# Software-pipeline reschedule of the fused tower kernel: the last expert block, its finish and the output store move one round later, with new instruction orders on all engines

A Trainium2 kernel in raw Bass, reviewed for correctness before it was run.

## The reference

~~~python
import numpy as np
import jax
import jax.numpy as jnp
def _softmax(x, axis=-1):
    return jax.nn.softmax(x, axis=axis)
def _gelu(x):
    return jax.nn.gelu(x, approximate=True)
def _silu(x):
    return jax.nn.silu(x)
def _sigmoid(x):
    return jax.nn.sigmoid(x)
def _layernorm(x, axis=-1, eps=1e-05):
    m = jnp.mean(x, axis=axis, keepdims=True)
    v = jnp.var(x, axis=axis, keepdims=True)
    return (x - m) / jnp.sqrt(v + eps)
def _scatter_add(tgt, idx, src, axis=0):
    return tgt.at[idx].add(src)
def _segment_sum(src, seg, n):
    return jax.ops.segment_sum(src, seg, n)
kernel_name = 'mk_lm_tower_d1_tok_ids512_r4_b547d7'
def setup_inputs(seed: int=0):
    np.random.seed(seed)
    _w = jnp.asarray
    def _rec_inputs():
        import jax
        import jax.numpy as jnp
        _rk = jax.random.key(seed)
        x = jax.random.randint(jax.random.fold_in(_rk, 1), (32, 512), 0, 125, jnp.int32)
        return x
    x = _rec_inputs()
    def _L0_tok_setup():
        import jax, jax.numpy as jnp
        import numpy as np
        QMAX = 127.0
        CTX = 2
        def fake_quant(w):
            scale = jnp.max(jnp.abs(w)) / QMAX
            wq = jnp.round(w / scale) * scale
            return w + jax.lax.stop_gradient(wq - w)
        key = jax.random.key(seed)
        k1, k2, k3 = jax.random.split(key, 3)
        y = jax.random.randint(k1, (64, 512), 0, 125, dtype=jnp.int64)
        emb_weight = jax.random.normal(k2, (125, 128), dtype=jnp.float32)
        conv_weight = jax.random.normal(k3, (128, 1, 2), dtype=jnp.float32)
        return {'y': y, 'emb_weight': emb_weight, 'conv_weight': conv_weight}
    _L0_tok_all = _L0_tok_setup()
    _L0_tok_in = {k: v for k, v in _L0_tok_all.items() if k in ('emb_weight', 'conv_weight')}
    del _L0_tok_all
    def _L0_attn_setup():
        import jax, jax.numpy as jnp
        import numpy as np
        B, S, D = (8, 512, 128)
        key = jax.random.key(seed)
        k1, k2 = jax.random.split(key)
        lstm_out = jax.random.normal(k1, (B, S, D), dtype=jnp.float32)
        limit = float(np.sqrt(6.0 / (D + D)))
        attention_weights = jax.random.uniform(k2, (D, D), dtype=jnp.float32, minval=-limit, maxval=limit)
        return {'lstm_out': lstm_out, 'attention_weights': attention_weights}
    _L0_attn_all = _L0_attn_setup()
    _L0_attn_in = {k: v for k, v in _L0_attn_all.items() if k in ('attention_weights',)}
    del _L0_attn_all
    def _L0_ffn_setup():
        import jax, jax.numpy as jnp
        import numpy as np
        B, C, IN_LEN, OUT_LEN, E, TOP_K, N_I = (1, 2048, 128, 128, 8, 2, 16)
        key = jax.random.key(seed)
        ks = jax.random.split(key, 8)
        w = lambda k, shape, sc=0.02: jax.random.normal(k, shape, dtype=jnp.float32) * sc
        return {'x': jax.random.normal(ks[0], (B, C, IN_LEN), dtype=jnp.float32), 'Ins_tk': jax.random.normal(ks[1], (B, N_I, OUT_LEN), dtype=jnp.float32), 'gate_w': w(ks[2], (IN_LEN, E)), 'expert_w': w(ks[3], (E, IN_LEN, OUT_LEN)), 'expert_b': jnp.zeros((E, OUT_LEN), dtype=jnp.float32), 'gamma_w': w(ks[4], (E, OUT_LEN)), 'beta_w': w(ks[5], (E, OUT_LEN, OUT_LEN)), 'rmod_w': w(ks[6], (OUT_LEN, E))}
    _L0_ffn_all = _L0_ffn_setup()
    _L0_ffn_in = {k: v for k, v in _L0_ffn_all.items() if k in ('Ins_tk', 'gate_w', 'expert_w', 'expert_b', 'gamma_w', 'beta_w', 'rmod_w')}
    del _L0_ffn_all
    return {'x': x, 'L0_tok_emb_weight': _L0_tok_in['emb_weight'], 'L0_tok_conv_weight': _L0_tok_in['conv_weight'], 'L0_attn_attention_weights': _L0_attn_in['attention_weights'], 'L0_ffn_Ins_tk': _L0_ffn_in['Ins_tk'], 'L0_ffn_gate_w': _L0_ffn_in['gate_w'], 'L0_ffn_expert_w': _L0_ffn_in['expert_w'], 'L0_ffn_expert_b': _L0_ffn_in['expert_b'], 'L0_ffn_gamma_w': _L0_ffn_in['gamma_w'], 'L0_ffn_beta_w': _L0_ffn_in['beta_w'], 'L0_ffn_rmod_w': _L0_ffn_in['rmod_w']}
def reference(x, L0_tok_emb_weight, L0_tok_conv_weight, L0_attn_attention_weights, L0_ffn_Ins_tk, L0_ffn_gate_w, L0_ffn_expert_w, L0_ffn_expert_b, L0_ffn_gamma_w, L0_ffn_beta_w, L0_ffn_rmod_w):
    import jax
    import jax.numpy as jnp
    def _L0_tok_ref(y, emb_weight, conv_weight):
        import jax, jax.numpy as jnp
        import numpy as np
        QMAX = 127.0
        CTX = 2
        def fake_quant(w):
            scale = jnp.max(jnp.abs(w)) / QMAX
            wq = jnp.round(w / scale) * scale
            return w + jax.lax.stop_gradient(wq - w)
        w_emb = fake_quant(emb_weight)
        e = w_emb[jnp.clip(y, 0)]
        e = e * (y >= 0)[..., None].astype(e.dtype)
        x = jnp.pad(e, ((0, 0), (CTX - 1, 0), (0, 0)))
        D = conv_weight.shape[0]
        w = fake_quant(conv_weight).transpose(2, 1, 0)
        out = jax.lax.conv_general_dilated(x, w, window_strides=(1,), padding='VALID', feature_group_count=D, dimension_numbers=('NWC', 'WIO', 'NWC'))
        return jax.nn.relu(out)
    def _L0_attn_ref(lstm_out, attention_weights):
        import jax, jax.numpy as jnp
        import numpy as np
        B, S, D = (8, 512, 128)
        proj = jnp.einsum('bsd,de->bse', lstm_out, attention_weights)
        scores = jnp.tanh(jnp.einsum('bsd,btd->bst', proj, lstm_out))
        attn = jax.nn.softmax(scores, axis=-1)
        return jnp.einsum('bst,btd->bsd', attn, lstm_out)
    def _L0_ffn_ref(x, Ins_tk, gate_w, expert_w, expert_b, gamma_w, beta_w, rmod_w):
        import jax, jax.numpy as jnp
        import numpy as np
        B, C, IN_LEN, OUT_LEN, E, TOP_K, N_I = (1, 2048, 128, 128, 8, 2, 16)
        Bx, Cx, L = x.shape
        xf = x.reshape(-1, L)
        ins = Ins_tk[0]
        router_gamma = jnp.mean(ins @ rmod_w, axis=0)
        logits = xf @ gate_w + router_gamma
        probs = jax.nn.softmax(logits.astype(jnp.float32), axis=-1)
        rw, sel = jax.lax.top_k(probs, TOP_K)
        combine = jnp.sum(jax.nn.one_hot(sel, E, dtype=rw.dtype) * rw[..., None], axis=1)
        gam = jnp.mean(ins @ gamma_w.T, axis=0)
        bet = jnp.einsum('nh,ehd->ed', ins, beta_w) / N_I
        eo = jnp.einsum('nl,eld->end', xf, expert_w) + expert_b[:, None, :]
        mod = gam[:, None, None] * eo + bet[:, None, :]
        out = jnp.einsum('ne,end->nd', combine, mod)
        return out.reshape(Bx, Cx, OUT_LEN)
    h = _L0_tok_ref(x, L0_tok_emb_weight, L0_tok_conv_weight)
    h = h + _L0_attn_ref(_layernorm(h, axis=-1), L0_attn_attention_weights)
    h = h + _L0_ffn_ref(_layernorm(h, axis=-1), L0_ffn_Ins_tk, L0_ffn_gate_w, L0_ffn_expert_w, L0_ffn_expert_b, L0_ffn_gamma_w, L0_ffn_beta_w, L0_ffn_rmod_w)
    return h
_drawn_inputs = setup_inputs
def setup_inputs(seed=0):
    import zlib
    import numpy as np
    out = dict(_drawn_inputs(seed))
    spreads = {'L0_ffn_expert_b': (0.0, 0.8)}
    factors = {'L0_ffn_Ins_tk': 4.672,
     'L0_ffn_gate_w': 5.907,
     'L0_ffn_expert_w': 8.0,
     'L0_ffn_gamma_w': 8.0,
     'L0_ffn_beta_w': 5.05,
     'L0_ffn_rmod_w': 8.0}
    for name, (base, spread) in spreads.items():
        noise = np.random.default_rng([zlib.crc32(name.encode()), seed]).standard_normal(out[name].shape)
        drawn = base * np.exp(spread * noise) if base else spread * noise
        out[name] = jnp.asarray(drawn.astype(out[name].dtype))
    for name, factor in factors.items():
        out[name] = (out[name] * factor).astype(out[name].dtype)
    return out
~~~

## The kernel before

This version passed the check below.

Parts that the change does not touch are left out, as marked.

~~~python
import concourse.bass as bass
from concourse import mybir
from contextlib import ExitStack
def tower_kernel(
    nc: bass.Bass,
    tokens: bass.AP,
    emb_weight: bass.AP,
    conv_weight: bass.AP,
    attn_weight: bass.AP,
    instructions: bass.AP,
    gate_weight: bass.AP,
    expert_weight: bass.AP,
    expert_bias: bass.AP,
    gamma_weight: bass.AP,
    beta_weight: bass.AP,
    rmod_weight: bass.AP,
    out: bass.AP,
):
    fp32 = mybir.dt.float32
    fp16 = mybir.dt.float16
    i32 = mybir.dt.int32
    ALU = mybir.AluOpType
    ACT = mybir.ActivationFunctionType
    AX = mybir.AxisListType
    ABSMAX = bass.bass_isa.ReduceOp.absmax
    B, S = tokens.shape
    V, D = emb_weight.shape
    E = gate_weight.shape[1]
    NI = instructions.shape[1]
    P = 128
    J = S // P
    HE = E // 2
    EPS = 1e-5
    QMAX = 127.0
    ROUND = 12582912.0
    LIFT = 1024.0
    TINY = 1e-30
    EXPONENT_BITS = 0x7F800000
    PROJ_SCALE = 2.0 ** -14
    MASKED = -1e30
    y_rows = tokens
    out_rows = out.rearrange("b (p j) d -> b p j d", j=J)
    ctx = ExitStack()
    with ctx:
        def sb(name, shape, dt):
            return ctx.enter_context(nc.sbuf_tensor(name, shape, dt))
        def sem(name):
            return ctx.enter_context(nc.semaphore(name))
# ... lines 49 to 101 left out
        onehot = [sb(f"onehot{n}", [P, S + 1], fp16) for n in range(2)]
        h1 = [sb(f"h1_{n}", [P, J, D], fp32) for n in range(4)]
        u1 = [sb(f"u1_{n}", [P, J, D + 4], fp32) for n in range(4)]
        shift1 = sb("shift1", [P, J], fp32)
        stats1 = sb("stats1", [P, J, 6], fp32)
        mv1 = sb("mv1", [P, J, 2], fp32)
        var1 = sb("var1", [P, J], fp32)
# ... lines 109 to 117 left out
        stats2 = sb("stats2", [P, J, 6], fp32)
        mv2 = sb("mv2", [P, J, 2], fp32)
        var2 = sb("var2", [P, J], fp32)
        rstd2 = sb("rstd2", [P, J], fp32)
        u2 = sb("u2", [P, J, D], fp32)
        u2T_hi = [sb(f"u2T_hi{n}", [P, S], fp16) for n in range(2)]
# ... lines 124 to 146 left out
        acc = [sb(f"acc{n}", [P, J, D], fp32) for n in range(2)]
        y_odd = [sb(f"y_odd{n}", [P, HE, D], fp32) for n in range(2)]
        sum2 = sb("sum2", [P, 2, D], fp32)
        sum1 = [sb(f"sum1_{n}", [P, D], fp32) for n in range(2)]
        out_sb = [sb(f"out_sb{n}", [P, J, D], fp32) for n in range(2)]
        def bank(name):
            return ctx.enter_context(nc.psum_tensor(name, [P, 512], fp32))
# ... lines 154 to 158 left out
        O_STEP = 256
# ... lines 160 to 169 left out
        y_loaded = [sem(f"y_loaded{n}") for n in range(2)]
        out_stored = [sem(f"out_stored{n}") for n in range(2)]
        onehot_ready = sem("onehot_ready")
        h_mm = sem("h_mm")
        h_relu = sem("h_relu")
        st1_done = sem("st1_done")
        mv1_done = sem("mv1_done")
        var1_done = sem("var1_done")
# ... lines 178 to 192 left out
        st2_done = sem("st2_done")
        mv2_done = sem("mv2_done")
        var2_done = sem("var2_done")
        rstd2_done = sem("rstd2_done")
        u2_done = sem("u2_done")
        u2_mm = sem("u2_mm")
# ... lines 199 to 204 left out
        zsum_done = sem("zsum_done")
        inv_done = sem("inv_done")
        ct_mm = sem("ct_mm")
        ct_done = sem("ct_done")
        b_mm = sem("b_mm")
        acc_init = sem("acc_init")
        y_even_mm = sem("y_even_mm")
        y_odd_mm = sem("y_odd_mm")
        acc_step = sem("acc_step")
        y_odd_done = sem("y_odd_done")
        y_sum = sem("y_sum")
        fin_done = sem("fin_done")
        RD = 12
        RP = 7
        RP_PACKED = 6
        UNROLL = 4
        LOOP_FROM, LOOP_TO = 4, 28
        FIRST_ROUND, END_ROUND = -3, B + 2
        def run(eng, body):
            for r in range(FIRST_ROUND, LOOP_FROM):
                body(r, r, r % UNROLL)
            with eng.Fori(LOOP_FROM // UNROLL, LOOP_TO // UNROLL) as turn:
                for k in range(UNROLL):
                    body(None, turn * UNROLL + k, k)
            for r in range(LOOP_TO, END_ROUND):
                body(r, r, r % UNROLL)
        def has(i, n):
            return i is None or 0 <= i + n < B
        def late(i, b, n=1):
            return i is None or b >= n
        block = ctx.enter_context(nc.Block())
        @block.sync
        def _(sp):
            sp.dma_start(emb[0:V, :], emb_weight).then_inc(loaded["emb"], 16)
            sp.dma_start(conv[:, :], conv_weight.rearrange("d o k -> (d o k)").partition_broadcast(P))\
              .then_inc(loaded["conv"], 16)
            sp.dma_start(y_bc[0][0:V, :], y_rows[0, :].partition_broadcast(V)).then_inc(y_loaded[0], 16)
            sp.dma_start(y_bc[1][0:V, :], y_rows[1, :].partition_broadcast(V)).then_inc(y_loaded[1], 16)
            sp.dma_start(attn_w[:, :], attn_weight).then_inc(loaded["attn"], 16)
            sp.dma_start(ins_w[:, :], instructions[0, :, :]).then_inc(loaded["small"], 16)
            sp.dma_start(gamma_w[:, :], gamma_weight).then_inc(loaded["small"], 16)
            sp.dma_start(rmod_w[:, :], rmod_weight).then_inc(loaded["small"], 16)
            sp.dma_start(gate_w[:, :], gate_weight).then_inc(loaded["gate"], 16)
            sp.dma_start(expert_w[:, :, :], expert_weight.rearrange("e l d -> l e d")).then_inc(loaded["expert"], 16)
            sp.dma_start(beta_w[:, :, :], beta_weight.rearrange("e h d -> h e d")).then_inc(loaded["beta"], 16)
            sp.dma_start(expert_b[:, :, :].rearrange("p e d -> p (e d)"),
                         expert_bias.rearrange("e d -> (e d)").partition_broadcast(P)).then_inc(loaded["bias"], 16)
            def body(i, r, k):
                if has(i, 4) and late(i, r + 4, 2):
                    sp.wait_ge(onehot_ready, r + 3)
                    sp.dma_start(y_bc[k % 2][0:V, :], y_rows[r + 4, :].partition_broadcast(V))\
                      .then_inc(y_loaded[k % 2], 16)
                if has(i, -2):
                    sp.wait_ge(fin_done, (r - 2) * J + J)
                    sp.dma_start(out_rows[r - 2, :, :, :], out_sb[k % 2][:, :, :]).then_inc(out_stored[k % 2], 16)
            run(sp, body)
            for n in range(2):
                sp.wait_ge(out_stored[n], 16 * (B // 2))
        @block.tensor
        def _(pe):
            pe.wait_ge(loaded["small"], 48)
            pe.wait_ge(consts_made, 1)
            nc.tensor.matmul(ps_a[:, 0:P], ins_w[:, :], sixteenth[:, :], start=True, stop=True).then_inc(means_mm, 1)
            nc.tensor.transpose(ps_b[:, 0:E], gamma_w[:, :], ident[0:E, 0:E]).then_inc(means_mm, 1)
            pe.wait_ge(means_out, 2)
            nc.tensor.matmul(ps_a[:, 0:E], ins_mean[:, :], rmod_w[:, :], start=True, stop=True)
            nc.tensor.matmul(ps_a[:, E:2 * E], ins_mean[:, :], gamma_t[:, :], start=True, stop=True).then_inc(means_mm, 1)
            pe.wait_ge(loaded["beta"], 16)
            for n in range(2):
                nc.tensor.matmul(ps_y[n][:, :], ins_mean[:, :], beta_w[:, n * HE:(n + 1) * HE, :],
                                 start=True, stop=True).then_inc(means_mm, 1)
            def body(i, r, k):
# ... lines 277 to 296 left out
                def embed(b, q):
# ... lines 298 to 300 left out
                    elif b == 1:
                        pe.wait_ge(h_relu, 1)
                    for j in range(J):
                        n = 0
# ... lines 305 to 311 left out
                def turn_u1(b, q):
                    pe.wait_ge(u1_done, b + 1)
                    if has(i, 2):
                        pe.wait_ge(h_relu, b + 2)
                    for j in range(J):
                        last = nc.tensor.transpose(ps_a[:, j * P:(j + 1) * P], u1[q][:, j, 0:D], ident[:, :])
                    last.then_inc(t_mm, 1)
                def project(b):
                    pe.wait_ge(utlo_done, b + 1)
                    for n, (a, c) in enumerate(((attn_hi, uT_hi), (attn_hi, uT_lo), (attn_lo, uT_hi))):
                        last = nc.tensor.matmul(ps_a[:, :], a[:, :], c[:, :], start=(n == 0), stop=(n == 2))
                    last.then_inc(p_mm, 1)
                def turn_u2(b):
                    pe.wait_ge(u2_done, b + 1)
                    if has(i, -2):
                        pe.wait_ge(acc_init, b)
                    for j in range(J):
# ... lines 329 to 341 left out
                                        ident16[:, :]).then_inc(ct_mm, 1)
                def bias_rows(b):
                    pe.wait_ge(ct_done, b + 1)
                    nc.tensor.matmul(ps_b[:, :], cT[:, :], bias_blocks[:, :, :], start=True, stop=True)\
                      .then_inc(b_mm, 1)
                def experts(b, q, j, half):
                    if j > 0 or late(i, b):
                        if half:
                            pe.wait_ge(y_odd_done, b * J + j)
                        else:
                            pe.wait_ge(acc_step, (b * J + j) * HE)
                    rows = slice(j * P, (j + 1) * P)
                    es = slice(half * HE, (half + 1) * HE)
                    for n, (a, c) in enumerate(((u2T_hi, expert_hi), (u2T_hi, expert_lo), (u2T_lo, expert_hi))):
                        last = nc.tensor.matmul(ps_y[half][:, :], a[q % 2][:, rows], c[:, es, :],
                                                start=(n == 0), stop=(n == 2))
                    last.then_inc(y_odd_mm if half else y_even_mm, 1)
                now, in1, in2, ago1, ago2 = has(i, 0), has(i, 1), has(i, 2), has(i, -1), has(i, -2)
                if now:
                    scores(0)
                if ago2:
                    turn_combine(r - 2)
                if now:
                    scores(1)
                if ago2:
                    bias_rows(r - 2)
                    experts(r - 2, k + 2, 0, 1)
                if now:
                    scores(2)
                if ago2:
                    experts(r - 2, k + 2, 0, 0)
                if now:
                    scores(3)
                if in2:
                    embed(r + 2, k + 2)
                if ago1:
                    turn_u2(r - 1)
                if now:
                    attend(0)
                if ago2:
                    experts(r - 2, k + 2, 1, 1)
                if now:
                    attend(1)
                if ago1:
                    gate(r - 1, k + 1)
                if in1:
                    turn_u1(r + 1, (k + 1) % 4)
                if ago2:
                    experts(r - 2, k + 2, 1, 0)
                if now:
                    attend(2)
                if ago2:
                    experts(r - 2, k + 2, 2, 1)
                if now:
                    attend(3)
                if in1:
                    project(r + 1)
                if ago2:
                    experts(r - 2, k + 2, 2, 0)
                    experts(r - 2, k + 2, 3, 1)
                    experts(r - 2, k + 2, 3, 0)
            pe.wait_ge(weights_ready, 1)
            run(pe, body)
        @block.scalar
        def _(act):
            act.wait_ge(means_mm, 1)
            nc.scalar.activation(ins_mean[:, :], ps_a[:, 0:P], ACT.Copy).then_inc(means_out, 1)
            act.wait_ge(means_mm, 2)
            nc.scalar.activation(gamma_t[:, :], ps_b[:, 0:E], ACT.Copy).then_inc(means_out, 1)
            act.wait_ge(weights_ready, 1)
            def body(i, r, k):
                def tanh(t):
                    act.wait_ge(s_mm, r * J + t + 1)
                    if t >= 2 or late(i, r):
                        act.wait_ge(exp_done, r * J + t - 1)
                    nc.scalar.activation(th[t % 2][:, :], ps_s[t % 2][:, :], ACT.Tanh, scale=unscale[:, 2:3])\
                      .then_inc(tanh_done, 1)
                def exp(t):
                    act.wait_ge(tanh_done, r * J + t + 1)
                    if t == 0 and late(i, r):
                        act.wait_ge(o_mm, r * 2)
                    nc.scalar.activation(probs[:, t, :], th[t % 2][:, :], ACT.Exp).then_inc(exp_done, 1)
                def relu(b, q):
                    act.wait_ge(h_mm, b + 1)
                    if late(i, b, 4):
                        act.wait_ge(h2_done, (b - 4) * 2 + 2)
                    nc.scalar.activation(h1[q][:, :, :], ps_a[:, :].rearrange("p (j d) -> p j d", j=J), ACT.Relu,
                                         scale=h_scale[:, 0:1]).then_inc(h_relu, 1)
                def norm_1(b, q):
                    act.wait_ge(shift1_done, b + 1)
                    if late(i, b, 4):
                        act.wait_ge(o_mm, (b - 4) * 2 + 2)
                    for j in range(J):
                        last = nc.scalar.activation(u1[q][:, j, 0:D], h1[q][:, j, :], ACT.Identity,
                                                    bias=shift1[:, j:j + 1], scale=rstd1[:, j:j + 1])
                    last.then_inc(u1_done, 1)
                def u1_hi(b):
# ... lines 439 to 441 left out
                    nc.scalar.activation(uT_hi[:, :], ps_a[:, :], ACT.Copy, scale=LIFT).then_inc(uthi_done, 1)
                def p_hi(b):
                    act.wait_ge(p_mm, b + 1)
                    nc.scalar.activation(pT_hi[:, :], ps_a[:, :], ACT.Copy, scale=PROJ_SCALE).then_inc(phi_done, 1)
# ... lines 446 to 451 left out
                    act.wait_ge(route, b * RD + 3)
                    nc.scalar.activation(expo[:, :, :], below[:, :, :], ACT.Exp).then_inc(gexp_done, 1)
                def c_out(b):
                    act.wait_ge(ct_mm, b + 1)
                    if late(i, b):
                        act.wait_ge(b_mm, b)
                    nc.scalar.activation(cT[:, :], ps_b[:, 0:P // 2].bitcast(fp16), ACT.Copy).then_inc(ct_done, 1)
                def y_out(b, q, j):
                    act.wait_ge(y_odd_mm, b * J + j + 1)
                    if j == 0:
                        act.wait_ge(route_p, b * RP + RP)
                    if j >= 2 or late(i, b):
                        act.wait_ge(y_sum, (b * J + j - 1) * 2 - 1)
                    for e in range(HE):
                        last = nc.scalar.activation(y_odd[j % 2][:, e, :], ps_y[1][:, e * D:(e + 1) * D], ACT.Copy,
                                                    scale=combine_y[q % 2][:, j, HE + e:HE + e + 1])
                    last.then_inc(y_odd_done, 1)
                now, in1, in2, ago1, ago2 = has(i, 0), has(i, 1), has(i, 2), has(i, -1), has(i, -2)
                if now:
                    tanh(0)
                if ago2:
                    c_out(r - 2)
                if now:
                    exp(0)
                    tanh(1)
                    exp(1)
                    tanh(2)
                    exp(2)
                if ago2:
                    y_out(r - 2, k + 2, 0)
                if now:
                    tanh(3)
                    exp(3)
                if in2:
                    relu(r + 2, (k + 2) % 4)
                if ago1:
                    u2_hi(r - 1, k + 1)
                if ago2:
                    y_out(r - 2, k + 2, 1)
                if in1:
                    u1_hi(r + 1)
                if ago1:
                    gate_exp(r - 1)
                if ago2:
                    y_out(r - 2, k + 2, 2)
                if in2:
                    norm_1(r + 2, (k + 2) % 4)
                if in1:
                    p_hi(r + 1)
                if ago2:
                    y_out(r - 2, k + 2, 3)
            run(act, body)
        @block.vector
        def _(dve):
            count = [0]
            def link(ins):
                count[0] += 1
                ins.then_inc(dve_setup, 1)
                dve.wait_ge(dve_setup, count[0])
            for n, (name, ap) in enumerate((("emb", emb[0:V, :]), ("conv", conv[:, :]), ("attn", attn_w[:, :]),
                                            ("gate", gate_w[:, :]))):
                if n == 0:
                    dve.wait_ge(amax_zeroed, 1)
                dve.wait_ge(loaded[name], 16)
                nc.vector.tensor_reduce(amax[0:ap.shape[0], n:n + 1], ap, AX.X, ALU.max,
                                        apply_absolute_value=True).then_inc(amax_found, 1)
# ... lines 518 to 555 left out
            for e in range(E):
                link(nc.vector.scalar_tensor_tensor(bias_all[:, e, :], expert_b[:, e, :], gam[:, e:e + 1],
                                                    ps_y[e // HE][:, (e % HE) * D:(e % HE + 1) * D],
                                                    ALU.mult, ALU.add))
            dve.wait_ge(consts_made, 2)
# ... lines 561 to 582 left out
                last = nc.vector.tensor_copy(bias_blocks[rows, j, :], bias_hi[rows, :])
                if j < J - 1:
                    link(last)
            last.then_inc(weights_ready, 1)
            def body(i, r, k):
                def one_hot(b, q):
                    dve.wait_ge(y_loaded[q % 2], 8 * (b - q % 2) + 16)
                    if late(i, b, 2):
                        dve.wait_ge(h_mm, b - 1)
                    nc.vector.tensor_scalar(onehot[q % 2][0:V, 1:S + 1], y_bc[q % 2][0:V, :], float(V - 1),
                                            vocab_id[0:V, 0:1], ALU.min, ALU.is_equal).then_inc(onehot_ready, 1)
                def aggregate(stats, mv, js, st_sem, mv_sem, at):
                    dve.wait_ge(st_sem, at)
                    nc.vector.memset(idle[:, :], 0.0)
                    for j in js:
                        last = nc.vector.bn_aggr(mv[:, j, :], stats[:, j, :])
                    last.then_inc(mv_sem, 1)
                def stats_1(b, q):
                    dve.wait_ge(h_relu, b + 1)
                    for j in range(J):
                        last = nc.vector.bn_stats(stats1[:, j, :], h1[q][:, j, :])
                    last.then_inc(st1_done, 1)
                def shift_1(b):
                    dve.wait_ge(rstd1_done, b + 1)
                    nc.vector.scalar_tensor_tensor(shift1[:, :], mv1[:, :, 0], -1.0, rstd1[:, :], ALU.mult, ALU.mult)\
                      .then_inc(shift1_done, 1)
                def u1_lo(b):
                    dve.wait_ge(uthi_done, b + 1)
                    nc.vector.scalar_tensor_tensor(uT_lo[:, :], ps_a[:, :], LIFT, uT_hi[:, :],
                                                   ALU.mult, ALU.subtract).then_inc(utlo_done, 1)
                def p_lo(b):
                    dve.wait_ge(phi_done, b + 1)
                    nc.vector.scalar_tensor_tensor(pT_lo[:, :], ps_a[:, :], PROJ_SCALE, pT_hi[:, :],
                                                   ALU.mult, ALU.subtract).then_inc(plo_done, 1)
                def invert_sums(o):
                    dve.wait_ge(o_mm, r * 2 + o + 1)
                    nc.vector.reciprocal(inv_z[:, o, :], ps_o[o][:, D::O_STEP]).then_inc(invz_done, 1)
                def residual(o):
                    dve.wait_ge(invz_done, r * 2 + o + 1)
                    for n in range(2):
                        j = 2 * o + n
                        last = nc.vector.scalar_tensor_tensor(
                            h2[k % 2][:, j, :], ps_o[o][:, n * O_STEP:n * O_STEP + D], inv_z[:, o, n:n + 1],
                            h1[k][:, j, :], ALU.mult, ALU.add)
                    last.then_inc(h2_done, 1)
                def stats_2(o):
                    dve.wait_ge(h2_done, r * 2 + o + 1)
                    for j in range(2 * o, 2 * o + 2):
                        last = nc.vector.bn_stats(stats2[:, j, :], h2[k % 2][:, j, :])
                    last.then_inc(st2_done, 1)
                def norm_2(b, q):
                    dve.wait_ge(rstd2_done, b + 1)
                    if late(i, b):
                        dve.wait_ge(u2_mm, b)
                    for j in range(J):
                        last = nc.vector.tensor_scalar(u2[:, j, :], h2[q % 2][:, j, :], mv2[:, j, 0:1],
                                                       rstd2[:, j:j + 1], ALU.subtract, ALU.mult)
                    last.then_inc(u2_done, 1)
                def u2_lo(b, q):
# ... lines 642 to 644 left out
                def over(x):
                    return x[:, :].unsqueeze(2).to_broadcast([P, J, E])
                def routing(b, n):
                    if n > 1:
                        dve.wait_ge(route, b * RD + n - 1)
                    if n == 1:
                        dve.wait_ge(g_mm, b + 1)
                        ins = nc.vector.scalar_tensor_tensor(
                            logits[:, :, :], ps_b[:, 0:J * E].rearrange("p (j e) -> p j e", j=J), unscale[:, 3:4],
                            router_gamma[:, :].unsqueeze(1).to_broadcast([P, J, E]), ALU.mult, ALU.add)
                    elif n == 2:
                        ins = nc.vector.tensor_reduce(top1[:, :], logits[:, :, :], AX.X, ALU.max)
                    elif n == 3:
                        ins = nc.vector.tensor_tensor(below[:, :, :], logits[:, :, :], over(top1), ALU.subtract)
                    elif n == 4:
                        ins = nc.vector.scalar_tensor_tensor(rank1[:, :, :], below[:, :, :], 0.0, first_wins[:, :, :],
                                                             ALU.is_equal, ALU.mult)
                    elif n == 5:
                        ins = nc.vector.tensor_reduce(best1[:, :], rank1[:, :, :], AX.X, ALU.max)
                    elif n == 6:
                        ins = nc.vector.tensor_tensor(pick1[:, :, :], rank1[:, :, :], over(best1), ALU.is_equal)
                    elif n == 7:
                        ins = nc.vector.scalar_tensor_tensor(rest[:, :, :], pick1[:, :, :], MASKED, below[:, :, :],
                                                             ALU.mult, ALU.add)
                    elif n == 8:
                        ins = nc.vector.tensor_reduce(top2[:, :], rest[:, :, :], AX.X, ALU.max)
                    elif n == 9:
                        ins = nc.vector.tensor_tensor(tied2[:, :, :], rest[:, :, :], over(top2), ALU.is_equal)
                    elif n == 10:
                        ins = nc.vector.tensor_tensor(rank2[:, :, :], tied2[:, :, :], first_wins[:, :, :], ALU.mult)
                    elif n == 11:
                        ins = nc.vector.tensor_reduce(best2[:, :], rank2[:, :, :], AX.X, ALU.max)
                    else:
                        ins = nc.vector.tensor_tensor(pick2[:, :, :], rank2[:, :, :], over(best2), ALU.is_equal)
                    ins.then_inc(route, 1)
                def softmax_sum(b):
                    dve.wait_ge(gexp_done, b + 1)
# ... lines 682 to 685 left out
                def start_acc(b, q):
                    dve.wait_ge(b_mm, b + 1)
                    if late(i, b, 2):
                        dve.wait_ge(fin_done, (b - 1) * J)
                    nc.vector.scalar_tensor_tensor(acc[q % 2][:, :, :].rearrange("p j d -> p (j d)"), ps_b[:, :],
                                                   unscale[:, 5:6], h2[q % 2][:, :, :].rearrange("p j d -> p (j d)"),
                                                   ALU.mult, ALU.add).then_inc(acc_init, 1)
                def add_expert(b, q, j, e):
                    if e == 0:
                        if j == 0:
                            dve.wait_ge(acc_init, b + 1)
                            dve.wait_ge(route_p, b * RP + RP)
                        dve.wait_ge(y_even_mm, b * J + j + 1)
                    else:
                        dve.wait_ge(acc_step, (b * J + j) * HE + e)
                    nc.vector.scalar_tensor_tensor(acc[q % 2][:, j, :], ps_y[0][:, e * D:(e + 1) * D],
                                                   combine_y[q % 2][:, j, e:e + 1], acc[q % 2][:, j, :],
                                                   ALU.mult, ALU.add).then_inc(acc_step, 1)
                now, in1, in2, ago1, ago2 = has(i, 0), has(i, 1), has(i, 2), has(i, -1), has(i, -2)
                if ago1:
                    norm_2(r - 1, k + 1)
                if has(i, 3):
                    one_hot(r + 3, k + 3)
                if ago2:
                    start_acc(r - 2, k + 2)
                    for e in range(HE):
                        add_expert(r - 2, k + 2, 0, e)
                if in2:
                    stats_1(r + 2, (k + 2) % 4)
                if ago1:
                    u2_lo(r - 1, k + 1)
                if in2:
                    aggregate(stats1, mv1, range(J), st1_done, mv1_done, r + 3)
                if now:
                    invert_sums(0)
                if ago1:
                    routing(r - 1, 1)
                if now:
                    residual(0)
                if in1:
                    u1_lo(r + 1)
                if ago1:
                    routing(r - 1, 2)
                if now:
                    stats_2(0)
                if ago1:
                    routing(r - 1, 3)
                for e in range(HE):
                    if ago2:
                        add_expert(r - 2, k + 2, 1, e)
                    if ago1:
                        routing(r - 1, 4 + e)
                if now:
                    aggregate(stats2, mv2, range(0, 2), st2_done, mv2_done, r * 2 + 1)
                if ago1:
                    softmax_sum(r - 1)
                    routing(r - 1, 8)
                if in2:
                    shift_1(r + 2)
                if ago1:
                    routing(r - 1, 9)
                    softmax_inv(r - 1)
                    routing(r - 1, 10)
                if now:
                    invert_sums(1)
                if ago1:
                    routing(r - 1, 11)
                if now:
                    residual(1)
                if ago1:
                    routing(r - 1, 12)
                if now:
                    stats_2(1)
                if in1:
                    p_lo(r + 1)
                if now:
                    aggregate(stats2, mv2, range(2, 4), st2_done, mv2_done, r * 2 + 2)
                if ago2:
                    for j in (2, 3):
                        for e in range(HE):
                            add_expert(r - 2, k + 2, j, e)
            run(dve, body)
        @block.gpsimd
        def _(pool):
            count = [0]
            def link(ins):
                count[0] += 1
                ins.then_inc(pool_setup, 1)
                pool.wait_ge(pool_setup, count[0])
            nc.gpsimd.memset(amax[:, :], 0.0).then_inc(amax_zeroed, 1)
            link(nc.gpsimd.memset(sixteenth[:, :], 1.0 / NI))
            link(nc.gpsimd.memset(ident[:, :], 0.0))
            nc.gpsimd.affine_select(out=ident[:, :], in_=ident[:, :], compare_op=ALU.not_equal, fill=1.0, base=0,
                                    pattern=[[-1, P]], channel_multiplier=1).then_inc(consts_made, 1)
            pool.wait_ge(consts_made, 1)
            link(nc.gpsimd.tensor_copy(ident16[:, :], ident[:, :]))
            link(nc.gpsimd.memset(row_expert[:, :, :], 0.0))
            link(nc.gpsimd.memset(lo_rows[:, :, :], 0.0))
# ... lines 784 to 805 left out
            def body(i, r, k):
                def rstd(mv, var, rs, mv_sem, at, var_sem, rs_sem, b):
                    pool.wait_ge(mv_sem, at)
                    nc.gpsimd.tensor_tensor(var[:, :], mv[:, :, 1], eps[:, :], ALU.add)\
# ... lines 810 to 812 left out
                def combine_weights(b, q):
                    at = [0]
                    def step(ins):
                        at[0] += 1
                        ins.then_inc(route_p, 1)
                        pool.wait_ge(route_p, b * RP + at[0])
                    def over(x):
# ... lines 820 to 835 left out
                    if late(i, b, 2):
                        pool.wait_ge(acc_step, (b - 1) * J * HE)
                    step(nc.gpsimd.tensor_tensor(combine_y[q % 2][:, :, :], combine[:, :, :],
                                                 unscale[:, 4:5].unsqueeze(2).to_broadcast([P, J, E]), ALU.mult))
                def sum_odd(b, j):
                    at = (b * J + j) * 2
                    pool.wait_ge(y_odd_done, b * J + j + 1)
                    y = y_odd[j % 2]
                    nc.gpsimd.tensor_tensor(sum2[:, :, :], y[:, 0:2, :], y[:, 2:4, :], ALU.add).then_inc(y_sum, 1)
                    pool.wait_ge(y_sum, at + 1)
                    nc.gpsimd.tensor_tensor(sum1[j % 2][:, :], sum2[:, 0, :], sum2[:, 1, :], ALU.add).then_inc(y_sum, 1)
                def finish(b, q, j):
                    pool.wait_ge(y_sum, (b * J + j + 1) * 2)
                    pool.wait_ge(acc_step, (b * J + j + 1) * HE)
                    if j == 0 and late(i, b, 2):
                        pool.wait_ge(out_stored[q % 2], 8 * (b - q % 2))
                    nc.gpsimd.tensor_tensor(out_sb[q % 2][:, j, :], acc[q % 2][:, j, :], sum1[j % 2][:, :], ALU.add)\
                      .then_inc(fin_done, 1)
                now, in1, in2, ago1, ago2 = has(i, 0), has(i, 1), has(i, 2), has(i, -1), has(i, -2)
                if ago2:
                    sum_odd(r - 2, 0)
                    finish(r - 2, k + 2, 0)
                if in2:
                    rstd(mv1, var1, rstd1, mv1_done, r + 3, var1_done, rstd1_done, r + 2)
                if ago2:
                    sum_odd(r - 2, 1)
                    finish(r - 2, k + 2, 1)
                    sum_odd(r - 2, 2)
                if ago1:
                    combine_weights(r - 1, k + 1)
                if now:
                    rstd(mv2, var2, rstd2, mv2_done, r * 2 + 2, var2_done, rstd2_done, r)
                if ago2:
                    finish(r - 2, k + 2, 2)
                    sum_odd(r - 2, 3)
                    finish(r - 2, k + 2, 3)
            pool.wait_ge(weights_ready, 1)
            run(pool, body)
_INS = ['x', 'L0_tok_emb_weight', 'L0_tok_conv_weight', 'L0_attn_attention_weights', 'L0_ffn_Ins_tk',
        'L0_ffn_gate_w', 'L0_ffn_expert_w', 'L0_ffn_expert_b', 'L0_ffn_gamma_w', 'L0_ffn_beta_w', 'L0_ffn_rmod_w']
def kernel(**inputs):
    import numpy as _np
    import concourse.bacc as _bacc
    from concourse import mybir as _mybir
    from concourse.bass_utils import run_bass_kernel_spmd as _run
    nc = _bacc.Bacc("TRN2", target_bir_lowering=False, num_devices=1)
    arrays, args = {}, []
    for name in _INS:
        a = _np.ascontiguousarray(inputs[name])
        arrays[f"in_{name}_dram"] = a
        args.append(nc.dram_tensor(f"in_{name}_dram", a.shape, _mybir.dt.from_np(a.dtype), kind="ExternalInput").ap())
    batch, seq = inputs['x'].shape
    width = inputs['L0_tok_emb_weight'].shape[1]
    args.append(nc.dram_tensor("out_dram", (batch, seq, width), _mybir.dt.float32, kind="ExternalOutput").ap())
# ... lines 890 to 893 left out
~~~

## The change

The change deepens the round pipeline. The fourth row block of a batch's expert accumulation, its final add and the output DMA now run in the following round, as batch `r - 3`, and one drain round is added through `END_ROUND = B + 3`. Independent Vector work (layernorm statistics, routing steps, expert additions) is interleaved more finely so that dependent instructions do not wait back to back. The second layernorm's `rstd` moves from the end of round `r` to the start of round `r + 1` on GpSimd, and the Tensor and Scalar orders are adjusted to feed the new sequence.

~~~diff
--- before.py
+++ after.py
@@ -218,9 +218,9 @@
         RP = 7
         RP_PACKED = 6
         UNROLL = 4
         LOOP_FROM, LOOP_TO = 4, 28
-        FIRST_ROUND, END_ROUND = -3, B + 2
+        FIRST_ROUND, END_ROUND = -3, B + 3
         def run(eng, body):
             for r in range(FIRST_ROUND, LOOP_FROM):
                 body(r, r, r % UNROLL)
             with eng.Fori(LOOP_FROM // UNROLL, LOOP_TO // UNROLL) as turn:
@@ -253,11 +253,12 @@
                 if has(i, 4) and late(i, r + 4, 2):
                     sp.wait_ge(onehot_ready, r + 3)
                     sp.dma_start(y_bc[k % 2][0:V, :], y_rows[r + 4, :].partition_broadcast(V))\
                       .then_inc(y_loaded[k % 2], 16)
-                if has(i, -2):
-                    sp.wait_ge(fin_done, (r - 2) * J + J)
-                    sp.dma_start(out_rows[r - 2, :, :, :], out_sb[k % 2][:, :, :]).then_inc(out_stored[k % 2], 16)
+                if has(i, -3):
+                    sp.wait_ge(fin_done, (r - 3) * J + J)
+                    sp.dma_start(out_rows[r - 3, :, :, :], out_sb[(k + 3) % 2][:, :, :])\
+                      .then_inc(out_stored[(k + 3) % 2], 16)
             run(sp, body)
             for n in range(2):
                 sp.wait_ge(out_stored[n], 16 * (B // 2))
         @block.tensor
@@ -355,9 +356,10 @@
                     for n, (a, c) in enumerate(((u2T_hi, expert_hi), (u2T_hi, expert_lo), (u2T_lo, expert_hi))):
                         last = nc.tensor.matmul(ps_y[half][:, :], a[q % 2][:, rows], c[:, es, :],
                                                 start=(n == 0), stop=(n == 2))
                     last.then_inc(y_odd_mm if half else y_even_mm, 1)
-                now, in1, in2, ago1, ago2 = has(i, 0), has(i, 1), has(i, 2), has(i, -1), has(i, -2)
+                now, in1, in2, in3 = has(i, 0), has(i, 1), has(i, 2), has(i, 3)
+                ago1, ago2, ago3 = has(i, -1), has(i, -2), has(i, -3)
                 if now:
                     scores(0)
                 if ago2:
                     turn_combine(r - 2)
@@ -367,14 +369,13 @@
                     bias_rows(r - 2)
                     experts(r - 2, k + 2, 0, 1)
                 if now:
                     scores(2)
-                if ago2:
-                    experts(r - 2, k + 2, 0, 0)
-                if now:
                     scores(3)
                 if in2:
                     embed(r + 2, k + 2)
+                if ago2:
+                    experts(r - 2, k + 2, 0, 0)
                 if ago1:
                     turn_u2(r - 1)
                 if now:
                     attend(0)
@@ -391,14 +392,14 @@
                 if now:
                     attend(2)
                 if ago2:
                     experts(r - 2, k + 2, 2, 1)
-                if now:
-                    attend(3)
+                    experts(r - 2, k + 2, 2, 0)
                 if in1:
                     project(r + 1)
-                if ago2:
-                    experts(r - 2, k + 2, 2, 0)
+                if now:
+                    attend(3)
+                if ago2:
                     experts(r - 2, k + 2, 3, 1)
                     experts(r - 2, k + 2, 3, 0)
             pe.wait_ge(weights_ready, 1)
             run(pe, body)
@@ -465,9 +466,10 @@
                     for e in range(HE):
                         last = nc.scalar.activation(y_odd[j % 2][:, e, :], ps_y[1][:, e * D:(e + 1) * D], ACT.Copy,
                                                     scale=combine_y[q % 2][:, j, HE + e:HE + e + 1])
                     last.then_inc(y_odd_done, 1)
-                now, in1, in2, ago1, ago2 = has(i, 0), has(i, 1), has(i, 2), has(i, -1), has(i, -2)
+                now, in1, in2, in3 = has(i, 0), has(i, 1), has(i, 2), has(i, 3)
+                ago1, ago2, ago3 = has(i, -1), has(i, -2), has(i, -3)
                 if now:
                     tanh(0)
                 if ago2:
                     c_out(r - 2)
@@ -476,13 +478,12 @@
                     tanh(1)
                     exp(1)
                     tanh(2)
                     exp(2)
-                if ago2:
-                    y_out(r - 2, k + 2, 0)
-                if now:
                     tanh(3)
                     exp(3)
+                if ago2:
+                    y_out(r - 2, k + 2, 0)
                 if in2:
                     relu(r + 2, (k + 2) % 4)
                 if ago1:
                     u2_hi(r - 1, k + 1)
@@ -493,12 +494,12 @@
                 if ago1:
                     gate_exp(r - 1)
                 if ago2:
                     y_out(r - 2, k + 2, 2)
+                if in1:
+                    p_hi(r + 1)
                 if in2:
                     norm_1(r + 2, (k + 2) % 4)
-                if in1:
-                    p_hi(r + 1)
                 if ago2:
                     y_out(r - 2, k + 2, 3)
             run(act, body)
         @block.vector
@@ -596,13 +597,14 @@
                     nc.vector.memset(idle[:, :], 0.0)
                     for j in js:
                         last = nc.vector.bn_aggr(mv[:, j, :], stats[:, j, :])
                     last.then_inc(mv_sem, 1)
-                def stats_1(b, q):
-                    dve.wait_ge(h_relu, b + 1)
-                    for j in range(J):
-                        last = nc.vector.bn_stats(stats1[:, j, :], h1[q][:, j, :])
-                    last.then_inc(st1_done, 1)
+                def stats_1(b, q, j):
+                    if j == 0:
+                        dve.wait_ge(h_relu, b + 1)
+                    ins = nc.vector.bn_stats(stats1[:, j, :], h1[q][:, j, :])
+                    if j == J - 1:
+                        ins.then_inc(st1_done, 1)
                 def shift_1(b):
                     dve.wait_ge(rstd1_done, b + 1)
                     nc.vector.scalar_tensor_tensor(shift1[:, :], mv1[:, :, 0], -1.0, rstd1[:, :], ALU.mult, ALU.mult)\
                       .then_inc(shift1_done, 1)
@@ -700,19 +702,40 @@
                         dve.wait_ge(acc_step, (b * J + j) * HE + e)
                     nc.vector.scalar_tensor_tensor(acc[q % 2][:, j, :], ps_y[0][:, e * D:(e + 1) * D],
                                                    combine_y[q % 2][:, j, e:e + 1], acc[q % 2][:, j, :],
                                                    ALU.mult, ALU.add).then_inc(acc_step, 1)
-                now, in1, in2, ago1, ago2 = has(i, 0), has(i, 1), has(i, 2), has(i, -1), has(i, -2)
+                now, in1, in2, in3 = has(i, 0), has(i, 1), has(i, 2), has(i, 3)
+                ago1, ago2, ago3 = has(i, -1), has(i, -2), has(i, -3)
+                if ago3:
+                    add_expert(r - 3, k + 3, 3, 0)
+                if in3:
+                    one_hot(r + 3, k + 3)
+                if ago3:
+                    add_expert(r - 3, k + 3, 3, 1)
+                if ago2:
+                    start_acc(r - 2, k + 2)
+                if ago3:
+                    add_expert(r - 3, k + 3, 3, 2)
                 if ago1:
                     norm_2(r - 1, k + 1)
-                if has(i, 3):
-                    one_hot(r + 3, k + 3)
-                if ago2:
-                    start_acc(r - 2, k + 2)
-                    for e in range(HE):
-                        add_expert(r - 2, k + 2, 0, e)
+                if ago3:
+                    add_expert(r - 3, k + 3, 3, 3)
+                if ago2:
+                    add_expert(r - 2, k + 2, 0, 0)
                 if in2:
-                    stats_1(r + 2, (k + 2) % 4)
+                    stats_1(r + 2, (k + 2) % 4, 0)
+                if ago2:
+                    add_expert(r - 2, k + 2, 0, 1)
+                if in2:
+                    stats_1(r + 2, (k + 2) % 4, 1)
+                if ago2:
+                    add_expert(r - 2, k + 2, 0, 2)
+                if in2:
+                    stats_1(r + 2, (k + 2) % 4, 2)
+                if ago2:
+                    add_expert(r - 2, k + 2, 0, 3)
+                if in2:
+                    stats_1(r + 2, (k + 2) % 4, 3)
                 if ago1:
                     u2_lo(r - 1, k + 1)
                 if in2:
                     aggregate(stats1, mv1, range(J), st1_done, mv1_done, r + 3)
@@ -721,50 +744,63 @@
                 if ago1:
                     routing(r - 1, 1)
                 if now:
                     residual(0)
+                if ago1:
+                    routing(r - 1, 2)
                 if in1:
                     u1_lo(r + 1)
                 if ago1:
-                    routing(r - 1, 2)
+                    routing(r - 1, 3)
                 if now:
                     stats_2(0)
                 if ago1:
-                    routing(r - 1, 3)
-                for e in range(HE):
-                    if ago2:
-                        add_expert(r - 2, k + 2, 1, e)
-                    if ago1:
-                        routing(r - 1, 4 + e)
+                    routing(r - 1, 4)
+                if ago2:
+                    add_expert(r - 2, k + 2, 1, 0)
+                if ago1:
+                    routing(r - 1, 5)
+                if ago2:
+                    add_expert(r - 2, k + 2, 1, 1)
+                if ago1:
+                    routing(r - 1, 6)
+                if ago2:
+                    add_expert(r - 2, k + 2, 1, 2)
+                if ago1:
+                    routing(r - 1, 7)
+                if ago2:
+                    add_expert(r - 2, k + 2, 1, 3)
+                if ago1:
+                    routing(r - 1, 8)
                 if now:
                     aggregate(stats2, mv2, range(0, 2), st2_done, mv2_done, r * 2 + 1)
                 if ago1:
                     softmax_sum(r - 1)
-                    routing(r - 1, 8)
+                    routing(r - 1, 9)
                 if in2:
                     shift_1(r + 2)
                 if ago1:
-                    routing(r - 1, 9)
                     softmax_inv(r - 1)
                     routing(r - 1, 10)
-                if now:
-                    invert_sums(1)
+                if ago2:
+                    add_expert(r - 2, k + 2, 2, 0)
                 if ago1:
                     routing(r - 1, 11)
-                if now:
-                    residual(1)
+                if ago2:
+                    add_expert(r - 2, k + 2, 2, 1)
                 if ago1:
                     routing(r - 1, 12)
-                if now:
-                    stats_2(1)
+                if ago2:
+                    add_expert(r - 2, k + 2, 2, 2)
                 if in1:
                     p_lo(r + 1)
-                if now:
+                if ago2:
+                    add_expert(r - 2, k + 2, 2, 3)
+                if now:
+                    invert_sums(1)
+                    residual(1)
+                    stats_2(1)
                     aggregate(stats2, mv2, range(2, 4), st2_done, mv2_done, r * 2 + 2)
-                if ago2:
-                    for j in (2, 3):
-                        for e in range(HE):
-                            add_expert(r - 2, k + 2, j, e)
             run(dve, body)
         @block.gpsimd
         def _(pool):
             count = [0]
@@ -850,26 +886,28 @@
                     if j == 0 and late(i, b, 2):
                         pool.wait_ge(out_stored[q % 2], 8 * (b - q % 2))
                     nc.gpsimd.tensor_tensor(out_sb[q % 2][:, j, :], acc[q % 2][:, j, :], sum1[j % 2][:, :], ALU.add)\
                       .then_inc(fin_done, 1)
-                now, in1, in2, ago1, ago2 = has(i, 0), has(i, 1), has(i, 2), has(i, -1), has(i, -2)
+                now, in1, in2, in3 = has(i, 0), has(i, 1), has(i, 2), has(i, 3)
+                ago1, ago2, ago3 = has(i, -1), has(i, -2), has(i, -3)
+                if ago3:
+                    finish(r - 3, k + 3, 3)
+                if ago1:
+                    rstd(mv2, var2, rstd2, mv2_done, (r - 1) * 2 + 2, var2_done, rstd2_done, r - 1)
                 if ago2:
                     sum_odd(r - 2, 0)
                     finish(r - 2, k + 2, 0)
                 if in2:
                     rstd(mv1, var1, rstd1, mv1_done, r + 3, var1_done, rstd1_done, r + 2)
                 if ago2:
                     sum_odd(r - 2, 1)
                     finish(r - 2, k + 2, 1)
+                if ago1:
+                    combine_weights(r - 1, k + 1)
+                if ago2:
                     sum_odd(r - 2, 2)
-                if ago1:
-                    combine_weights(r - 1, k + 1)
-                if now:
-                    rstd(mv2, var2, rstd2, mv2_done, r * 2 + 2, var2_done, rstd2_done, r)
-                if ago2:
                     finish(r - 2, k + 2, 2)
                     sum_odd(r - 2, 3)
-                    finish(r - 2, k + 2, 3)
             pool.wait_ge(weights_ready, 1)
             run(pool, body)
 _INS = ['x', 'L0_tok_emb_weight', 'L0_tok_conv_weight', 'L0_attn_attention_weights', 'L0_ffn_Ins_tk',
         'L0_ffn_gate_w', 'L0_ffn_expert_w', 'L0_ffn_expert_b', 'L0_ffn_gamma_w', 'L0_ffn_beta_w', 'L0_ffn_rmod_w']
~~~

## The check

The check is the build for the chip, then a run in the instruction-level simulator with its race detector on. The run must end, and the outputs must be finite and agree with the reference within bounds. The ways it can end:

A. it passes
B. a data race: two accesses to the same memory (SBUF, PSUM or DRAM) that nothing orders, a PSUM bank conflict among them
C. a semaphore race: a wait that different increments can meet, or an increment or clear that is not ordered with a wait and can change what the wait sees
D. deadlock or hang: instructions wait on each other for ever, whether the build finds the cycle, the simulator stops, or the run times out
E. NaN or inf turns up in an output or on the way
F. wrong values: finite, but they differ from the reference by more than the check allows
G. a read of memory that was never written or still holds another tile's data, or an access out of bounds
H. the build refuses the kernel: no space, an operand or instruction that the hardware rules do not allow, or a check of the builder such as low-precision accumulation
I. the chip stops the program with an error

## The review, before the run

The highest risk is ordering between engines. Every engine runs its own in-order stream, and this change moves work across round boundaries on Vector and GpSimd at once.

**Start of a round, Vector against GpSimd (least trusted).** Vector now issues `add_expert(r - 3, k + 3, 3, 0)`, `one_hot`, expert 1, `start_acc`, expert 2, `norm_2(r - 1, k + 1)`, and only then `add_expert(r - 3, k + 3, 3, 3)`. GpSimd issues `finish(r - 3, k + 3, 3)` first and then `rstd(mv2, ..., rstd2_done, r - 1)`.

- `norm_2` begins with `dve.wait_ge(rstd2_done, b + 1)`, which is `rstd2_done >= r`. Only the `rstd` behind `finish` supplies that increment.
- `finish` contains `pool.wait_ge(acc_step, (b * J + j + 1) * HE)`. Its last increment comes from `add_expert(..., 3, 3)`, which stands behind `norm_2` on Vector.

With numbers, the first round that has `ago3` is r = 3, with J = 4 and HE = 4:

- Batch 0 has given 12 increments of `acc_step` for j = 0..2. Experts 0, 1 and 2 of j = 3 bring it to 15.
- `norm_2(2)` needs `rstd2_done >= 3`. Rounds 1 and 2 produced batches 0 and 1, so it stands at 2.
- GpSimd sits in `finish(0, 6, 3)` needing `acc_step >= 16`, so it never reaches `rstd` for batch 2.

Each stream waits for an instruction that lies behind the other's wait. No other place increments `acc_step`: `add_expert`'s own wait, `(b * J + j) * HE + e`, confirms one step per call. The hidden lines of `rstd` cannot help, because GpSimd does not get to them.

The rest then stalls. The Tensor engine stops at `experts(1, ..., 0, 0)`, which also needs `acc_step >= 16`. SP needs `fin_done >= 4` and sees 3. The old order avoided this: `rstd` for batch r ran at the end of round r, before `finish(r - 2, k + 2, 2)`, and nothing it needed stood behind `norm_2`.

**Could something fail earlier, in rounds -3 to 2?**

- `mv2` and `rstd2`: `aggregate` for batch r overwrites `mv2` after `norm_2(r - 1)`, which has waited for GpSimd's `rstd`. `u2_lo` follows `norm_2` through the transpose. Safe.
- `h2[k % 2]`: `start_acc(r - 2)` reads it before `residual(0)` writes it, with the `acc_init` wait in between. Safe.
- `acc`: parity `k + 3` matches `r - 3`, and `start_acc` still waits `fin_done >= (b - 1) * J`. Safe.
- `combine_y`: `combine_weights(r - 1)` waits `acc_step >= (r - 2) * 16`, which covers the late j = 3 block. Scalar's reads are covered by `sum_odd(r - 3, 3)` in the previous round. Safe.
- `combine_weights` before `sum_odd(r - 2, 2)`: Scalar's `y_out` j = 3 needs only `sum_odd` j = 1, so no cycle arises there.
- `ps_y`: both halves still wait on `acc_step` or `y_odd_done`. `ps_b`: `turn_u2` still waits on `acc_init`. Safe.
- `sum1` and `y_odd`: same waits and the same in-order reuse on GpSimd as before.
- `stats_1` split by j: one wait at j = 0, and one increment at j = 3 on the last in-order instruction, as before.
- `project` before `attend(3)`: it needs `u1_lo(r + 1)`, which follows `residual(0)` and needs only the first half of attention. Safe.
- `p_hi` before `norm_1`: neither depends on the other in that order.

**Output store.** `out_sb[(k + 3) % 2]` has the right parity. The store of batch b - 2 is issued in round b + 1, before `finish(b)` in round b + 2 needs it. The extra round stores batch 31, and 16 stores per buffer give 256. The counts are right but never reached.

**Shapes, dtypes, numerics.** Operands and arithmetic are unchanged, so new NaN, wrong values or a build refusal have little ground.

Chances: A 2%, B 2%, C 1%, D 93%, E 0.5%, F 0.5%, G 0.5%, H 0.3%, I 0.2%.

Forecast: D.

## The result

The version deadlocked.

~~~text
DeadlockException: Deadlock detected!
simulate(): machine quiescent with 16 timeline(s) still parked — deadlock:
  core 0 I-1955: parked on SemWait { wait: SyncWait { sync_type: semaphore, id: 147, ant_name: Some("u2_mm"), wait_mode: sem_ge_imm, wait_value: Some(3), wait_reg: None }, receive_overhead_ns: 4 }
  core 0 I-3222: parked on SemWait { wait: SyncWait { sync_type: semaphore, id: 145, ant_name: Some("rstd2_done"), wait_mode: sem_ge_imm, wait_value: Some(3), wait_reg: None }, receive_overhead_ns: 11 }
  core 0 I-4833: parked on SemWait { wait: SyncWait { sync_type: semaphore, id: 162, ant_name: Some("acc_step"), wait_mode: sem_ge_imm, wait_value: Some(16), wait_reg: None }, receive_overhead_ns: 35 }
  core 0 I-4835: parked on DeviceAcquire { device: Engine { engine: Pool, component: WAIT_STAGE }, role: OTHER, parts: DeviceParts { mask: 65535, mode: 0 } }
  core 0 I-4837: parked on DeviceAcquire { device: Engine { engine: Pool, component: WAIT_STAGE }, role: OTHER, parts: DeviceParts { mask: 65535, mode: 0 } }
  core 0 I-4839: parked on DeviceAcquire { device: Engine { engine: Pool, component: WAIT_STAGE }, role: OTHER, parts: DeviceParts { mask: 65535, mode: 0 } }
  core 0 I-4841: parked on DeviceAcquire { device: Engine { engine: Pool, component: WAIT_STAGE }, role: OTHER, parts: DeviceParts { mask: 65535, mode: 0 } }
  core 0 I-4843: parked on DeviceAcquire { device: Engine { engine: Pool, component: WAIT_STAGE }, role: OTHER, parts: DeviceParts { mask: 65535, mode: 0 } }
  core 0 I-544: parked on DeviceAcquire { device: Engine { engine: PE, component: WAIT_STAGE }, role: OTHER, parts: DeviceParts { mask: 65535, mode: 0 } }
  core 0 I-544: parked on SemWait { wait: SyncWait { sync_type: semaphore, id: 162, ant_name: Some("acc_step"), wait_mode: sem_ge_imm, wait_value: Some(16), wait_reg: None }, receive_overhead_ns: 29 }
  core 0 I-545: parked on DeviceAcquire { device: Engine { engine: PE, component: WAIT_STAGE }, role: OTHER, parts: DeviceParts { mask: 65535, mode: 0 } }
  core 0 I-546: parked on DeviceAcquire { device: Engine { engine: PE, component: WAIT_STAGE }, role: OTHER, parts: DeviceParts { mask: 65535, mode: 0 } }
  core 0 I-548: parked on DeviceAcquire { device: Engine { engine: PE, component: WAIT_STAGE }, role: OTHER, parts: DeviceParts { mask: 65535, mode: 0 } }
  core 0 I-77: parked on SemWait { wait: SyncWait { sync_type: semaphore, id: 165, ant_name: Some("fin_done"), wait_mode: sem_ge_imm, wait_value: Some(4), wait_reg: None }, receive_overhead_ns: 0 }
  Core 0: PL waits for DVE, DVE waits for PL.
[cut]
~~~

## The repair

A later version passed the same check. Against the failing version:

~~~diff
--- before.py
+++ after.py
@@ -883,22 +883,22 @@
                 def finish(b, q, j):
                     pool.wait_ge(y_sum, (b * J + j + 1) * 2)
                     pool.wait_ge(acc_step, (b * J + j + 1) * HE)
                     if j == 0 and late(i, b, 2):
                         pool.wait_ge(out_stored[q % 2], 8 * (b - q % 2))
                     nc.gpsimd.tensor_tensor(out_sb[q % 2][:, j, :], acc[q % 2][:, j, :], sum1[j % 2][:, :], ALU.add)\
                       .then_inc(fin_done, 1)
                 now, in1, in2, in3 = has(i, 0), has(i, 1), has(i, 2), has(i, 3)
                 ago1, ago2, ago3 = has(i, -1), has(i, -2), has(i, -3)
+                if ago1:
+                    rstd(mv2, var2, rstd2, mv2_done, (r - 1) * 2 + 2, var2_done, rstd2_done, r - 1)
                 if ago3:
                     finish(r - 3, k + 3, 3)
-                if ago1:
-                    rstd(mv2, var2, rstd2, mv2_done, (r - 1) * 2 + 2, var2_done, rstd2_done, r - 1)
                 if ago2:
                     sum_odd(r - 2, 0)
                     finish(r - 2, k + 2, 0)
                 if in2:
                     rstd(mv1, var1, rstd1, mv1_done, r + 3, var1_done, rstd1_done, r + 2)
                 if ago2:
                     sum_odd(r - 2, 1)
                     finish(r - 2, k + 2, 1)
                 if ago1:
~~~

## Why

**The fault.** Two in-order streams each hold the other's missing increment behind their own wait.

On Vector, the code order at the head of a round is: experts 0, 1 and 2 of the late block, then `norm_2(r - 1, k + 1)`, then `add_expert(r - 3, k + 3, 3, 3)`. `norm_2` opens with `dve.wait_ge(rstd2_done, b + 1)`.

On GpSimd, the code order is `finish(r - 3, k + 3, 3)`, then `rstd(mv2, var2, rstd2, mv2_done, (r - 1) * 2 + 2, var2_done, rstd2_done, r - 1)`. `finish` holds `pool.wait_ge(acc_step, (b * J + j + 1) * HE)`.

So `norm_2` waits for the `rstd` that stands behind `finish`, while `finish` waits for the `add_expert` that stands behind `norm_2`.

**The numbers.** `ago3` is first true at r = 3, the last unrolled round before the loop, with J = 4 and HE = 4.

- Batch 0 gave 12 steps of `acc_step` for j = 0..2 in round 2. The three experts ahead of `norm_2` in round 3 bring it to 15.
- `finish(0, 6, 3)` needs (0 + 3 + 1) * 4 = 16.
- `norm_2` for batch 2 needs `rstd2_done >= 3`. Rounds 1 and 2 ran `rstd` for batches 0 and 1, which makes 2.

The tool prints these two waits: `rstd2_done` at 3 and `acc_step` at 16. Its summary is "PL waits for DVE, DVE waits for PL."

The other named waits follow from the cycle.

- `experts(1, ..., 0, 0)` on the Tensor engine also needs `acc_step` 16.
- SP needs `fin_done` 4, and batch 0 has only three finishes.
- The wait on `u2_mm` at 3 fits the consumer of the second transpose. `turn_u2` for batch 2 would supply it, but that call stands behind the stalled `experts` and needs `norm_2` as well.

**Why the old order ran.** `rstd` for batch r stood at the end of round r, ahead of the last finishes. All of a batch's `add_expert` calls ended in their own round, before the next round's `norm_2`. No increment that `rstd` for batch r, or the GpSimd work ahead of it, needed stood behind that same batch's `norm_2`, which came at the head of round r + 1.

**The repair.** It swaps two GpSimd blocks, so that `rstd` for batch r - 1 comes before `finish(r - 3, k + 3, 3)`; it touches nothing else.

`rstd` waits on `mv2_done >= (r - 1) * 2 + 2`, whose increments Vector issued in round r - 1. GpSimd can therefore raise `rstd2_done`, Vector passes `norm_2` and issues the fourth expert, `acc_step` reaches 16 and `finish` runs. The cycle is gone, and no wait is weakened or dropped, so this is a cure.

The rest of the change is the same in the version that passed. That covers the late store, `END_ROUND = B + 3`, the split `stats_1` and the moves on the Tensor and Scalar engines. None of it had to change for the check to pass.

Moving `norm_2` behind `add_expert(r - 3, k + 3, 3, 3)` on Vector would break the cycle too, by the same trace (not run).

**Not settled.** The log is cut, gives instruction numbers without source lines, and prints wanted values but not the current ones. The 15 and the 2 are counts from the code. The line of the parked wait on `u2_mm` is left out above; the `u2_mm` wait shown in `norm_2` is not it, since Vector is parked on `rstd2_done` ahead of it.

## On a chip

Yes: the waits are ordinary semaphore waits in the program, so Vector and GpSimd would stop for ever and the run would most likely end in a timeout. This rests on the order in the code and on the Trainium skill's page "Debugging Trainium Hangs", which names an unsatisfiable set of semaphore waits as a cause of hangs; no chip run is shown.

## The review in hindsight

The review was right, in the letter and in the place. The deciding step was to write the heads of both streams side by side and ask, for each wait, where its last increment stands: "Its last increment comes from `add_expert(..., 3, 3)`, which stands behind `norm_2` on Vector."

It then fixed the first round with `ago3` as r = 3 and worked out `acc_step` 16 and `rstd2_done` 3. Both values appear in the tool's message. It also foretold the Tensor engine's wait on `acc_step` 16 and SP's wait on `fin_done` 4.

It did not foretell the parked wait on `u2_mm`, whose line is left out above. That wait is a consequence of the cycle and does not bear on the verdict. The later version passed with the rest of the change unaltered, which agrees with the review's list of places found safe.

## What to carry to other kernels

When work moves across a round boundary on two engines at once, write both engines' new orders side by side. For every wait in a moved block, find the increment that completes it and check which waits stand ahead of that increment in its own stream. Totals can balance while the order still closes a cycle, so count at the first trip on which the moved block is active. On an in-order stream, prefer to issue the work that another engine needs early ahead of the work that waits for that engine's late result, and check the waits and the buffer reuse of both again after the move.
